# A change to a kernel

A Trainium2 kernel in raw Bass. Each change is traced through the code before it is run; then its result is given, and at the end why.

## The inputs

From the reference program:

~~~python
kernel_name = 'mk_gnn_preln_d1_gnn_r8_7c8c53'
_drawn_inputs = setup_inputs
def setup_inputs(seed: int=0):
    np.random.seed(seed)
    _w = jnp.asarray
    def _rec_inputs():
        import jax
        import jax.numpy as jnp
        _gk = jax.random.key(seed)
        x = -0.0005121 + 1.001 * jax.random.normal(jax.random.fold_in(_gk, 1), (6250, 64), jnp.float32)
        src = jax.random.randint(jax.random.fold_in(_gk, 2), (200000,), 0, 6250, jnp.int32)
        dst = jnp.minimum((6250 * jax.random.uniform(jax.random.fold_in(_gk, 3), (200000,)) ** 2.0).astype(jnp.int32), 49999)
        _o = jnp.argsort(dst, stable=True)
        src = src[_o]
        dst = dst[_o]
        edge_attr_64 = 0.000189758 + 1.00013 * jax.random.normal(jax.random.fold_in(_gk, 12), (200000, 64), jnp.float32)
        return (x, src, dst, edge_attr_64)
    x, src, dst, edge_attr_64 = _rec_inputs()
    def _L0_gnn_setup():
        import jax, jax.numpy as jnp
        import numpy as np
        N_NODES = 6250
        N_EDGES = 100000
        D_NODE = 64
        HID = 64
        N_TGT = 64
        def _init_linear(key, fan_in, fan_out):
            kw, kb = jax.random.split(key)
            bound = 1.0 / np.sqrt(fan_in)
            W = jax.random.uniform(kw, (fan_in, fan_out), minval=-bound, maxval=bound, dtype=jnp.float32)
            b = jax.random.uniform(kb, (fan_out,), minval=-bound, maxval=bound, dtype=jnp.float32)
            return (W, b)
        key = jax.random.key(seed)
        ks = jax.random.split(key, 8)
        x = jax.random.normal(ks[0], (N_NODES, D_NODE), dtype=jnp.float32)
        edge_index = jax.random.randint(ks[1], (2, N_EDGES), 0, N_NODES, dtype=jnp.int64)
        edge_attr = jax.random.normal(ks[2], (N_EDGES, HID), dtype=jnp.float32)
        u = jax.random.normal(ks[3], (1, 16), dtype=jnp.float32)
        batch = jnp.zeros((N_NODES,), dtype=jnp.int64)
        W1a, b1a = _init_linear(ks[4], D_NODE + HID, HID)
        W1b, b1b = _init_linear(ks[5], HID, HID)
        W2a, b2a = _init_linear(ks[6], D_NODE + HID, HID)
        W2b, b2b = _init_linear(ks[7], HID, N_TGT)
        return {'x': x, 'edge_index': edge_index, 'edge_attr': edge_attr, 'u': u, 'batch': batch, 'W1a': W1a, 'b1a': b1a, 'W1b': W1b, 'b1b': b1b, 'W2a': W2a, 'b2a': b2a, 'W2b': W2b, 'b2b': b2b}
    _L0_gnn_all = _L0_gnn_setup()
    _L0_gnn_in = {k: v for k, v in _L0_gnn_all.items() if k in ('u', 'W1a', 'b1a', 'W1b', 'b1b', 'W2a', 'b2a', 'W2b', 'b2b')}
    del _L0_gnn_all
    return {'x': x, 'src': src, 'dst': dst, 'edge_attr_64': edge_attr_64, 'L0_gnn_u': _L0_gnn_in['u'], 'L0_gnn_W1a': _L0_gnn_in['W1a'], 'L0_gnn_b1a': _L0_gnn_in['b1a'], 'L0_gnn_W1b': _L0_gnn_in['W1b'], 'L0_gnn_b1b': _L0_gnn_in['b1b'], 'L0_gnn_W2a': _L0_gnn_in['W2a'], 'L0_gnn_b2a': _L0_gnn_in['b2a'], 'L0_gnn_W2b': _L0_gnn_in['W2b'], 'L0_gnn_b2b': _L0_gnn_in['b2b']}
def setup_inputs(seed=0):
    import zlib
    import numpy as np
    out = dict(_drawn_inputs(seed))
    spreads = {}
    factors = {'edge_attr_64': 8.0,
     'L0_gnn_W1a': 6.748,
     'L0_gnn_b1a': 8.0,
     'L0_gnn_W1b': 2.915,
     'L0_gnn_b1b': 5.064,
     'L0_gnn_b2a': 5.473}
    for name, (base, spread) in spreads.items():
        noise = np.random.default_rng([zlib.crc32(name.encode()), seed]).standard_normal(out[name].shape)
        drawn = base * np.exp(spread * noise) if base else spread * noise
        out[name] = jnp.asarray(drawn.astype(out[name].dtype))
    for name, factor in factors.items():
        out[name] = (out[name] * factor).astype(out[name].dtype)
    return out
~~~

## The kernel

This version passes the check below. Parts that the changes do not touch are left out, as marked.

~~~python
import concourse.bass as bass
from concourse import mybir
from contextlib import ExitStack
N_NODES, D, N_EDGES = 6250, 64, 200000
# ... lines 5 to 18 stand in the diff
NODES = NT * P
# ... lines 20 to 43 stand in the diff
        def pb(name, shape, dt=f32):
            return ctx.enter_context(nc.psum_tensor(name, shape, dt))
        def sem(name):
            return ctx.enter_context(nc.semaphore(name))
        p_table = nc.dram_tensor("p_table", [NODES, D], f32).ap()
        digits = nc.dram_tensor("digits", [4, EDGES], bf16).ap()
        bases = nc.dram_tensor("bases", [1, ALL], i32).ap()
        sums = [nc.dram_tensor(f"sums{k}", [NODES, W], f32).ap() for k in range(TABLES)]
        ident = sb("ident", [P, P])
        upto = sb("upto", [P, P])
        spread = sb("spread", [4, 2, P], bf16)
        wts = sb("wts", [P, WCOLS])
# ... lines 56 to 61 stand in the diff
        xc = sb("xc", [P, NT, D])
        stat = sb("stat", [P, 3, NT])
# ... lines 64 to 93 stand in the diff
        gidx = sb("gidx", [P, RING, TPG], i32)
        grow = sb("grow", [P, RING, TPG, D])
# ... lines 96 to 100 left out
        vv = sb("vv", [P, RING, TPG, W])
        srcs_ps = [pb(f"srcs_ps{b}", [P, 512]) for b in range(2)]
        dsts_ps = [pb(f"dsts_ps{b}", [P, 512]) for b in range(2)]
        z_ps = [pb(f"z_ps{b}", [P, 512]) for b in range(2)]
        c_ps = [pb(f"c_ps{b}", [P, 512]) for b in range(2)]
        (x_in, w_in, src_in, dst_in, rows_in0, rows_in1, digits_out, bases_out, base_in, base_row_in, ptab_out,
# ... lines 107 to 117 stand in the diff
            sem(n) for n in ("h_ready", "ht_raw", "ht_ready", "ht_kept", "p_raw", "p_ready"))
        et_in, wp_in, dig_in, gathered = ([sem(f"{n}{s}") for s in range(RING)] for n in ("et_in", "wp_in", "dig_in", "gathered"))
        scattered = [sem(f"scattered{k}") for k in range(TABLES)]
        ids_ready, onehot_ready, same_ready, z_ready, zsum_ready, gidx_ready, relu_ready, comb_ready, rows_ready, groups_ended, rank_ready = (
            sem(n) for n in ("ids_ready", "onehot_ready", "same_ready", "z_ready", "zsum_ready", "gidx_ready", "relu_ready",
# ... lines 123 to 159 stand in the diff
                    for s in range(RING):
                        g = i * RING + s
                        sp.wait_ge(z_ready, done(g + 1))
                        load(s, g + RING)
                        sp.dma_start(et[0:D, s, :], e_t[:, bass.ds((g + RING) * GE, GE)]).then_inc(et_in[s], 16)
# ... lines 165 to 180 stand in the diff
                nc.gpsimd.memset(upto[:], 1.0).then_inc(consts_ready, 1)
                nc.gpsimd.iota(trash_i[:], pattern=[[0, 1]], base=TRASH, channel_multiplier=1).then_inc(consts_ready, 1)
                nc.gpsimd.iota(wlane_i[:], pattern=[[0, 1]], base=1 - D, channel_multiplier=1).then_inc(consts_ready, 1)
                nc.gpsimd.memset(spread[:], 0.0).then_inc(consts_ready, 1)
                pool.wait_ge(consts_ready, 5)
                nc.gpsimd.affine_select(out=ident[:], in_=ident[:], compare_op=ALU.not_equal, fill=1.0, base=0,
# ... lines 187 to 207 stand in the diff
                            out=grow[:, slot, k, :], out_offset=None, in_=p_table[:, :],
                            in_offset=bass.IndirectOffsetOnAxis(ap=gidx[:, slot, k:k + 1], axis=0),
# ... lines 210 to 220 stand in the diff
                            out_offset=bass.IndirectOffsetOnAxis(ap=sidx[:, slot, k:k + 1], axis=0),
# ... lines 222 to 296 stand in the diff
                    main(z_ready)
                with act.Else():
                    main(zsum_ready)
                def mlp(b, m):
                    act.wait_ge(at_raw, done(m + 1))
                    act.wait_ge(hid_raw, done(m - 1))
                    nc.scalar.activation(at_st[:, b, :], srcs_ps[b][0:W, :], ACT.Copy).then_inc(at_ready, 1)
                    act.wait_ge(hid_raw, done(m + 1))
                    act.wait_ge(res_raw, done(m - 1))
                    nc.scalar.activation(hid_st[0:D, b, :], z_ps[b][0:D, :], ACT.Relu).then_inc(hid_ready, 1)
                turns_of_two(act, mlp)
            @block.vector
            def _(dve):
                steps = [0]
                def step(ins):
# ... lines 312 to 324 stand in the diff
                mean = stat[:, 0, :].rearrange("p (t a) -> p t a", a=1).to_broadcast([P, NT, D])
                step(nc.vector.tensor_tensor(xc[:], xs[:], mean, ALU.subtract))
                step(nc.vector.tensor_tensor(sq, xc[:], xc[:], ALU.mult))
                nc.vector.tensor_reduce(stat[:, 1, :], sq, AX.X, ALU.add).then_inc(var_ready, 1)
                dve.wait_ge(std_ready, 1)
                step(nc.vector.reciprocal(stat[:, 0, :], stat[:, 2, :]))
                def norm(b, m):
# ... lines 332 to 363 stand in the diff
                step(nc.vector.tensor_scalar(basew[:], basew[:], 1.0, None, ALU.subtract))
                def compare(slot, g):
                    b = slot % 2
                    dve.wait_ge(ids_ready, done(g + 1))
                    dve.wait_ge(z_ready, done(g - RING + 1))
                    nc.vector.tensor_scalar(et[D:P, slot, :], dsts_ps[b][D:P, :], basew[D:P, bass.ds(g, 1)], None,
                                            ALU.is_equal).then_inc(onehot_ready, 1)
                    dve.wait_ge(comb_ready, done(g - 1))
                    for k in range(TPG):
                        ins = nc.vector.scalar_tensor_tensor(
# ... lines 374 to 377 left out
                    dve.wait_ge(rank_ready, (g * 2 + 1) + START)
                    nc.vector.scalar_tensor_tensor(out=pick[:, b, :], in0=rank[:, b, :], scalar=1.0,
                                                   in1=src_t[:, bass.ds(g * TPG, TPG)], op0=ALU.is_equal,
                                                   op1=ALU.mult).then_inc(rank_ready, 1)
                    dve.wait_ge(rank_ready, (g * 2 + 2) + START)
                    dve.wait_ge(groups_ended, done(g - RING + 1))
                    nc.vector.tensor_scalar(sidx[:, slot, :], pick[:, b, :], trash[:, 0:1], None, ALU.add).then_inc(same_ready, 1)
                def add(slot, turn, g):
                    b = slot % 2
# ... lines 387 to 417 stand in the diff
                    nc.vector.tensor_tensor(a_st[:, b, :, :], total[:, bass.ds(m * TPG, TPG), :], rcount, ALU.mult).then_inc(a_ready, 1)
                def result(b, m):
                    dve.wait_ge(res_raw, done(m + 1))
# ... lines 421 to 441 stand in the diff
                                 start=True, stop=True).then_inc(wc_raw, 1)
                def transposes(b, m):
                    pe.wait_ge(h_ready, done(m + 1))
                    pe.wait_ge(ht_ready, done(m - 1))
                    pe.sem_inc(pe_past, 1)
                    for k in range(TPG):
                        t = nc.tensor.transpose(srcs_ps[b][0:D, k * P:(k + 1) * P], h_st[:, b, k, :], ident[:])
                    t.then_inc(ht_raw, 1)
                def p_rows(b, m):
                    pe.wait_ge(ht_ready, done(m + 1))
                    pe.wait_ge(p_ready, done(m - 1))
                    for k in range(TPG):
# ... lines 454 to 472 stand in the diff
                def ids(slot, turn, g):
                    b = slot % 2
                    pe.wait_ge(dig_in[slot], (turn + 1) * 16)
                    pe.wait_ge(same_ready, done(g - 1))
                    nc.tensor.matmul(dsts_ps[b][:], spread[:, 1, :], dig[:, slot, :], start=True, stop=True)
                    nc.tensor.matmul(srcs_ps[b][:], spread[:, 0, :], dig[:, slot, :], start=True, stop=True).then_inc(ids_ready, 1)
                def z(slot, turn, g):
                    b = slot % 2
                    pe.wait_ge(et_in[slot], (turn + 1) * 16)
                    pe.wait_ge(wp_in[slot], (turn + 1) * 16)
                    pe.wait_ge(relu_ready, done(g - 1))
                    pe.wait_ge(onehot_ready, done(g + 1))
                    for k in range(TPG):
                        t = nc.tensor.matmul(z_ps[b][:, k * D:(k + 1) * D], et[:, slot, k * P:(k + 1) * P], wp[:, slot, :],
                                             start=True, stop=True)
                    t.then_inc(z_ready, 1)
                def combine(slot, g):
                    b = slot % 2
                    pe.wait_ge(same_ready, done(g + 1))
                    pe.wait_ge(relu_ready, done(g + 1))
                    pe.wait_ge(rows_ready, done(g - 1))
                    for k in range(TPG):
                        t = nc.tensor.matmul(c_ps[b][:, k * W:(k + 1) * W], same[:, b, k, :], rr[:, b, k, :],
                                             start=True, stop=True)
# ... lines 497 to 509 stand in the diff
                def mean_t(b, m):
                    pe.wait_ge(a_ready, done(m + 1))
                    pe.wait_ge(at_ready, done(m - 1))
                    pe.sem_inc(pe_past, 1)
                    for k in range(TPG):
                        t = nc.tensor.transpose(srcs_ps[b][0:W, k * P:(k + 1) * P], a_st[:, b, k, :], ident[:])
                    t.then_inc(at_raw, 1)
                def mlp(b, m):
# ... lines 518 to 521 left out
                    nc.tensor.matmul(z_ps[b][0:D, :], wc[:], at_st[:, b, :], start=False, stop=True).then_inc(hid_raw, 1)
                    pe.wait_ge(hid_ready, done(m + 1))
                    pe.wait_ge(res_ready, done(m - 1))
                    for k in range(TPG):
# ... lines 526 to 532 stand in the diff
    import concourse.bacc as bacc
    from concourse.bass_utils import run_bass_kernel_spmd
    more = EDGES - N_EDGES
    e_t = np.pad(np.asarray(edge_attr_64), ((0, more), (0, 0))).T
    src_p = np.pad(np.asarray(src), (0, more), constant_values=PAD_NODE)
# ... lines 538 to 550 stand in the diff
    nc = bacc.Bacc("TRN2", target_bir_lowering=False, num_devices=1)
    args = [nc.dram_tensor(n, a.shape, mybir.dt.from_np(a.dtype), kind="ExternalInput").ap() for n, a in arrays.items()]
# ... lines 553 to 556 left out
~~~

## The check

Each version is built for the chip and then run in the instruction-level simulator with its race detector on. The run must end, and the outputs must be finite and agree with the reference within bounds. A version can fail by a data race, a semaphore race, a deadlock, NaN or inf, wrong values, a read of memory that it has not written, or a refusal by the build. The simulator fills memory that was never written with NaN and refuses most reads of bytes that still belong to an earlier tile. The race detector takes semaphore waits and drains, with what follows from them, as order. Queue order serves between TensorE's matmuls and transposes, except in the row-tile case below; on another engine it does not order a compute instruction's write after an earlier compute instruction's read, whatever the distance. It also counts as data races, when nothing orders them, two engines on one PSUM bank and 32-partition quadrant, reads included; two matmuls from different row tiles of one tiling mode into one bank and quadrant; and two Pool instructions in which different Q7 cores both read or both write the same 16 partitions, the cores being counted from each operand's start partition. A wait on an engine's compute instruction covers its earlier compute instructions. Most reads of SBUF or PSUM bytes last written under another tensor's name are refused, padding included.

## Change 1, to the kernel above

~~~diff
--- before.py
+++ after.py
@@ -5,14 +5,15 @@
 P = 128
 TPG = 4
 GE = P * TPG
-RING = 4
-TURNS = -(-N_EDGES // (GE * RING))
-GROUPS = TURNS * RING
-EXTRA = 8
-ALL = GROUPS + EXTRA
+RING = 6
+GROUPS = -(-N_EDGES // GE)
+TURNS = GROUPS // RING
+LEFT = GROUPS % RING
+ROWG = 4
+ROWP = -(-(GROUPS + RING) // ROWG)
+ALL = ROWP * ROWG
 EDGES = ALL * GE
 COLS = EDGES // P
-ROWP = ALL // RING
 NT = -(-N_NODES // P)
 NT += -NT % TPG
 NTURNS = NT // TPG
@@ -20,24 +21,25 @@
 W = D + 1
 PAD_NODE = N_NODES
 TRASH = N_NODES + 1
-REUSE = 1
-TABLES = TPG * REUSE
+TABLES = 6
+LAG = -(-TABLES // TPG)
 WIN = P - D
 START = RING + 1
 EPS = 1e-5
 C_W1A_TOP = 0
 C_W1A_BOT = C_W1A_TOP + D
-C_W1B_T = C_W1A_BOT + RING * D
+C_W1B_T = C_W1A_BOT + D
 C_W2A_TOP = C_W1B_T + W
 C_W2A_BOT = C_W2A_TOP + D
 C_W2B = C_W2A_BOT + D
 WCOLS = C_W2B + D
+CHUNKS = [(0, 1)] + [(m, m + 4) for m in range(1, NTURNS, 4)]
 def done(n):
     return n + START
 def gnn_kernel(nc, x, e_t, src_col, dst_col, src_row, dst_row, weights, out):
     f32, i32, bf16 = mybir.dt.float32, mybir.dt.int32, mybir.dt.bfloat16
     ALU, ACT, AX = mybir.AluOpType, mybir.ActivationFunctionType, mybir.AxisListType
-    assert TRASH + P <= NODES
+    assert TRASH + P <= NODES and RING * TPG % TABLES == 0 and RING % 2 == 0 and NTURNS % 4 == 1
     with ExitStack() as ctx:
         def sb(name, shape, dt=f32):
             return ctx.enter_context(nc.sbuf_tensor(name, shape, dt))
@@ -56,6 +58,7 @@
         wc = sb("wc", [W, D])
         trash_i = sb("trash_i", [P, 1], i32)
         trash = sb("trash", [P, 1])
+        untrash = sb("untrash", [P, 1])
         epsb = sb("epsb", [P, 1])
         ones = sb("ones", [ROWP, P])
         xs = sb("xs", [P, NT, D])
@@ -64,30 +67,27 @@
         h_st = sb("h_st", [P, 2, TPG, D])
         ht_st = sb("ht_st", [W, 2, GE])
         ht = sb("ht", [W, NODES])
-        tab = [sb(f"tab{k}", [P, NT * W]) for k in range(4)]
+        tab = [sb(f"tab{k}", [P, NT * W]) for k in range(TABLES)]
         a_st = sb("a_st", [P, 2, TPG, W])
         at_st = sb("at_st", [W, 2, GE])
-        hid_st = sb("hid_st", [W, 2, GE])
-        sq = tab[1][:, 0:NT * D].rearrange("p (t d) -> p t d", d=D)
+        hid_st = ht_st
+        sq = tab[5][:, 0:NT * D].rearrange("p (t d) -> p t d", d=D)
         srcf = sb("srcf", [P, COLS])
         src_t = sb("src_t", [P, COLS])
-        dsti = sb("dsti", [P, COLS], i32)
+        dsti = tab[5][:, 0:COLS].bitcast(i32)
         basew = sb("basew", [P, ALL])
         base_i = sb("base_i", [P, ALL], i32)
         wlane_i = sb("wlane_i", [P, 1], i32)
         wlane = sb("wlane", [P, 1])
-        glow = sb("glow", [ROWP, 2, RING])
-        glow_i = sb("glow_i", [ROWP, RING], i32)
-        wide = sb("wide", [ROWP, RING])
+        glow = sb("glow", [ROWP, 2, ROWG])
+        glow_i = sb("glow_i", [ROWP, ROWG], i32)
+        wide = sb("wide", [ROWP, ROWG])
         wides = sb("wides", [ROWP, 1])
         fits = sb("fits", [P, 1])
         fits_i = sb("fits_i", [P, 1], i32)
         ids_i = src_t[:].bitcast(i32)
-        row_i = [sb(f"row_i{r}", [ROWP, RING * GE], i32) for r in range(2)]
-        dig_i = tab[3][0:ROWP, 0:RING * GE].bitcast(i32)
-        dig_j = tab[2][0:ROWP, 0:RING * GE].bitcast(i32)
-        dig_b = sb("dig_b", [ROWP, 4, RING * GE], bf16)
-        dstf = tab[1][0:ROWP, 0:RING * GE]
+        row_i = [tab[1 + r][0:ROWP, 0:ROWG * GE].bitcast(i32) for r in range(2)]
+        row_d = [tab[3 + r][0:ROWP, 0:ROWG * GE].bitcast(bf16).rearrange("p (d c) -> p d c", d=2) for r in range(2)]
         et = sb("et", [P, RING, GE])
         wp = sb("wp", [P, RING, D])
         dig = sb("dig", [4, RING, GE], bf16)
@@ -107,11 +107,13 @@
          res_out) = (
             sem(n) for n in ("x_in", "w_in", "src_in", "dst_in", "rows_in0", "rows_in1", "digits_out", "bases_out",
                              "base_in", "base_row_in", "ptab_out", "res_out"))
-        sums_in = [sem(f"sums_in{k}") for k in range(TABLES)]
+        sums_in = [sem(f"sums_in{c}") for c in range(len(CHUNKS))]
         rows_in = [rows_in0, rows_in1]
-        zeros_ready, consts_ready, ones_ready, digits_ready, bases_ready, wides_ready, fits_raw, flag_ready, wc_raw, wc_ready = (
-            sem(n) for n in ("zeros_ready", "consts_ready", "ones_ready", "digits_ready", "bases_ready", "wides_ready",
+        hi_ready, lo_ready = ([sem(f"{n}{r}") for r in range(2)] for n in ("hi_ready", "lo_ready"))
+        zeros_ready, consts_ready, ones_ready, src_ready, bases_ready, wides_ready, fits_raw, flag_ready, wc_raw, wc_ready = (
+            sem(n) for n in ("zeros_ready", "consts_ready", "ones_ready", "src_ready", "bases_ready", "wides_ready",
                              "fits_raw", "flag_ready", "wc_raw", "wc_ready"))
+        pool_sum = sem("pool_sum")
         dve_step, var_ready, std_ready, pool_past, pe_past = (
             sem(n) for n in ("dve_step", "var_ready", "std_ready", "pool_past", "pe_past"))
         h_ready, ht_raw, ht_ready, ht_kept, p_raw, p_ready = (
@@ -123,37 +125,55 @@
                              "comb_ready", "rows_ready", "groups_ended", "rank_ready"))
         total_ready, a_ready, at_raw, at_ready, hid_raw, hid_ready, res_raw, res_ready = (
             sem(n) for n in ("total_ready", "a_ready", "at_raw", "at_ready", "hid_raw", "hid_ready", "res_raw", "res_ready"))
+        def ended(t):
+            return 16 * (1 + len(range(t, GROUPS * TPG, TABLES)))
+        def main_loop(eng, step):
+            with eng.Fori(0, TURNS) as i:
+                for s in range(RING):
+                    step(s, i, i * RING + s)
+            for s in range(LEFT):
+                step(s, TURNS, TURNS * RING + s)
         def turns_of_two(eng, turn):
             with eng.Fori(0, NTURNS // 2) as i:
                 for b in range(2):
                     turn(b, i * 2 + b)
             if NTURNS % 2:
                 turn(0, NTURNS - 1)
+        def one_ahead(eng, first, second):
+            first(0, 0)
+            with eng.Fori(0, NTURNS // 2) as i:
+                for b in range(2):
+                    first(1 - b, i * 2 + b + 1)
+                    second(b, i * 2 + b)
+            second(0, NTURNS - 1)
         with nc.Block() as block:
             @block.sync
             def _(sp):
+                sp.dma_start(row_i[0], dst_row).then_inc(rows_in[0], 16)
                 sp.dma_start(xs[:], x.rearrange("(p t) d -> p t d", t=NT)).then_inc(x_in, 16)
-                for r, row in enumerate((dst_row, src_row)):
-                    sp.dma_start(row_i[r][:], row).then_inc(rows_in[r], 16)
+                sp.dma_start(row_i[1], src_row).then_inc(rows_in[1], 16)
                 sp.dma_start(wts[:], weights).then_inc(w_in, 16)
-                sp.dma_start(dsti[:], dst_col).then_inc(dst_in, 16)
                 for s in range(RING):
                     sp.dma_start(et[0:D, s, :], e_t[:, s * GE:(s + 1) * GE]).then_inc(et_in[s], 16)
                 sp.wait_ge(bases_ready, 1)
-                sp.dma_start(bases.rearrange("a (p r) -> (a p) r", r=RING), glow_i[:]).then_inc(bases_out, 16)
-                sp.wait_ge(digits_ready, 2)
-                sp.dma_start(digits[2:4].rearrange("r (p c) -> p r c", p=ROWP), dig_b[:, 2:4, :]).then_inc(digits_out, 16)
-                sp.wait_ge(digits_ready, 4)
-                sp.dma_start(digits[0:2].rearrange("r (p c) -> p r c", p=ROWP), dig_b[:, 0:2, :]).then_inc(digits_out, 16)
+                sp.dma_start(bases.rearrange("a (p r) -> (a p) r", r=ROWG), glow_i[:]).then_inc(bases_out, 16)
                 sp.wait_ge(bases_out, 16)
                 sp.dma_start(base_i[:], bases.to_broadcast([P, ALL])).then_inc(base_in, 16)
+                for r, at in enumerate((2, 0)):
+                    sp.wait_ge(hi_ready[r], 1)
+                    sp.wait_ge(lo_ready[r], 1)
+                    sp.dma_start(digits[at:at + 2].rearrange("d (p c) -> p d c", p=ROWP), row_d[r]).then_inc(digits_out, 16)
+                table, half = p_table.rearrange("(p t) d -> p t d", t=NT), NTURNS // 2
+                for m, n in ((0, half), (half, NTURNS)):
+                    sp.wait_ge(p_ready, done(n))
+                    sp.dma_start(table[:, m * TPG:n * TPG, :], xc[:, m * TPG:n * TPG, :]).then_inc(ptab_out, 16)
                 sp.wait_ge(base_in, 16)
                 sp.wait_ge(digits_out, 32)
+                sp.wait_ge(ptab_out, 32)
                 def load(slot, g):
                     base = sp.value_load(base_i[0:1, bass.ds(g, 1)], min_val=0, max_val=N_NODES - 1)
                     sp.dma_start(dig[:, slot, :], digits[:, bass.ds(g * GE, GE)]).then_inc(dig_in[slot], 16)
                     sp.dma_start(wp[D:P, slot, :], p_table[bass.ds(base, WIN), :]).then_inc(wp_in[slot], 16)
-                sp.wait_ge(ptab_out, 16)
                 for s in range(RING):
                     load(s, s)
                 with sp.Fori(0, TURNS) as i:
@@ -165,16 +185,23 @@
                 for s in range(RING):
                     for ring in (et_in, wp_in, dig_in):
                         sp.wait_ge(ring[s], 16 * (TURNS + 1))
-                for k in range(TABLES):
-                    sp.wait_ge(scattered[k], 16 * (GROUPS // REUSE + 1))
-                    sp.dma_start(tab[k][:], sums[k].rearrange("(p t) w -> p (t w)", t=NT)).then_inc(sums_in[k], 16)
-                sp.wait_ge(res_ready, done(NTURNS))
+                sp.wait_ge(relu_ready, done(GROUPS + 1))
+                for t in range(TABLES):
+                    sp.wait_ge(scattered[t], ended(t))
+                for c, (m, n) in enumerate(CHUNKS):
+                    for t in range(TABLES):
+                        sp.dma_start(tab[t][:, m * TPG * W:n * TPG * W],
+                                     sums[t].rearrange("(p t) w -> p (t w)", t=NT)[:, m * TPG * W:n * TPG * W]
+                                     ).then_inc(sums_in[c], 16)
                 full = N_NODES // NT
                 rest = N_NODES - full * NT
-                sp.dma_start(out[0:full * NT, :].rearrange("(p t) d -> p t d", t=NT), xc[0:full, :, :]).then_inc(res_out, 16)
+                rows = out[0:full * NT, :].rearrange("(p t) d -> p t d", t=NT)
+                for m, n in ((0, CHUNKS[-1][0]), CHUNKS[-1]):
+                    sp.wait_ge(res_ready, done(n))
+                    sp.dma_start(rows[:, m * TPG:n * TPG, :], xc[0:full, m * TPG:n * TPG, :]).then_inc(res_out, 16)
                 sp.dma_start(out[full * NT:, :].rearrange("(p t) d -> p t d", t=rest),
                              xc[full:full + 1, 0:rest, :]).then_inc(res_out, 16)
-                sp.wait_ge(res_out, 32)
+                sp.wait_ge(res_out, 48)
             @block.gpsimd
             def _(pool):
                 nc.gpsimd.memset(ident[:], 0.0).then_inc(consts_ready, 1)
@@ -187,21 +214,24 @@
                                         pattern=[[-1, P]], channel_multiplier=1).then_inc(consts_ready, 1)
                 nc.gpsimd.affine_select(out=upto[:], in_=upto[:], compare_op=ALU.is_ge, fill=0.0, base=0,
                                         pattern=[[-1, P]], channel_multiplier=1).then_inc(consts_ready, 1)
-                nc.gpsimd.affine_select(out=spread[:], in_=spread[:], compare_op=ALU.not_equal, fill=float(P), base=0,
+                nc.gpsimd.affine_select(out=spread[:], in_=spread[:], compare_op=ALU.not_equal, fill=1.0, base=0,
                                         pattern=[[-2, 2], [0, P]], channel_multiplier=1).then_inc(consts_ready, 1)
                 pool.wait_ge(consts_ready, 8)
                 nc.gpsimd.affine_select(out=spread[:], in_=spread[:], compare_op=ALU.not_equal, fill=1.0, base=-1,
                                         pattern=[[-2, 2], [0, P]], channel_multiplier=1).then_inc(consts_ready, 1)
+                nc.gpsimd.tensor_copy(trash[:], trash_i[:]).then_inc(consts_ready, 1)
+                nc.gpsimd.tensor_copy(wlane[:], wlane_i[:]).then_inc(consts_ready, 1)
+                pool.wait_ge(consts_ready, 11)
+                nc.gpsimd.tensor_scalar(untrash[:], trash[:], -1.0, None, ALU.mult).then_inc(consts_ready, 1)
                 nc.gpsimd.memset(tab[0][:], 0.0).then_inc(zeros_ready, 1)
+                nc.gpsimd.memset(ht[D:W, :], 1.0).then_inc(ones_ready, 1)
                 pool.wait_ge(zeros_ready, 1)
+                pool.wait_ge(x_in, 16)
                 for k in range(TABLES):
                     pool.dma_start(sums[k].rearrange("(p t) w -> p (t w)", t=NT), tab[0][:]).then_inc(scattered[k], 16)
-                pool.sem_inc(ht_kept, START)
-                def keep(b, m):
-                    pool.wait_ge(ht_ready, done(m + 1))
-                    nc.gpsimd.tensor_copy(ht[:, bass.ds(m * GE, GE)], ht_st[:, b, :]).then_inc(ht_kept, 1)
-                pool.wait_ge(ones_ready, 5)
-                turns_of_two(pool, keep)
+                for r in range(2):
+                    pool.wait_ge(hi_ready[r], 1)
+                    nc.gpsimd.tensor_tensor(row_d[r][:, 1, :], row_i[r], row_d[r][:, 0, :], ALU.subtract).then_inc(lo_ready[r], 1)
                 def gather(slot):
                     for k in range(TPG):
                         nc.gpsimd.indirect_dma_start(
@@ -210,11 +240,11 @@
                         ).then_inc(gathered[slot], 16)
                 def scatter(slot, turn, g):
                     for k in range(TPG):
-                        t = (slot % REUSE) * TPG + k
+                        before, t = divmod(slot * TPG + k, TABLES)
                         if k == 0:
                             pool.wait_ge(same_ready, done(g + 1))
                             pool.wait_ge(rows_ready, done(g + 1))
-                        pool.wait_ge(scattered[t], (turn * (RING // REUSE) + slot // REUSE + 1) * 16)
+                        pool.wait_ge(scattered[t], (turn * (RING * TPG // TABLES) + before + 1) * 16)
                         pool.sem_inc(pool_past, 1)
                         nc.gpsimd.indirect_dma_start(
                             out=sums[t][:, :],
@@ -222,75 +252,76 @@
                             in_=vv[:, slot, k, :], in_offset=None, compute_op=ALU.add,
                         ).then_inc(scattered[t], 16)
                     pool.sem_inc(groups_ended, 1)
-                pool.sem_inc(groups_ended, START - REUSE)
+                pool.sem_inc(groups_ended, START - LAG)
                 pool.wait_ge(flag_ready, 1)
                 fit = pool.value_load(fits_i[0:1, 0:1], min_val=0, max_val=1)
                 with pool.If(fit == 1):
-                    with pool.Fori(0, TURNS) as i:
-                        for s in range(RING):
-                            scatter(s, i, i * RING + s)
+                    main_loop(pool, scatter)
                 with pool.Else():
-                    pool.wait_ge(ptab_out, 16)
-                    pool.wait_ge(gidx_ready, done(0))
+                    pool.dma_start(dsti, dst_col).then_inc(dst_in, 16)
+                    pool.wait_ge(ptab_out, 32)
+                    pool.wait_ge(gidx_ready, done(1))
                     for s in range(RING - 1):
                         gather(s)
-                    with pool.Fori(0, TURNS) as i:
-                        for s in range(RING):
-                            g = i * RING + s
-                            pool.wait_ge(gidx_ready, done(g))
-                            pool.wait_ge(zsum_ready, done(g))
-                            pool.sem_inc(pool_past, 1)
-                            gather((s + RING - 1) % RING)
-                            scatter(s, i, g)
-                    for s in range(RING - 1):
-                        pool.wait_ge(gathered[s], 16 * TPG * (TURNS + 1))
-                    pool.wait_ge(gathered[RING - 1], 16 * TPG * TURNS)
+                    def both(slot, turn, g):
+                        pool.wait_ge(gidx_ready, done(g + 1))
+                        pool.wait_ge(zsum_ready, done(g))
+                        pool.sem_inc(pool_past, 1)
+                        gather((slot + RING - 1) % RING)
+                        scatter(slot, turn, g)
+                    main_loop(pool, both)
+                    for s in range(RING):
+                        pool.wait_ge(gathered[s], 16 * TPG * len(range(s, GROUPS + RING - 1, RING)))
+                for c, (m, n) in enumerate(CHUNKS):
+                    part = slice(m * TPG * W, n * TPG * W)
+                    pool.wait_ge(sums_in[c], 16 * TABLES)
+                    for t in (4, 5):
+                        nc.gpsimd.tensor_tensor(tab[3][:, part], tab[3][:, part], tab[t][:, part], ALU.add).then_inc(pool_sum, 1)
+                        pool.wait_ge(pool_sum, 2 * c + t - 3)
             @block.scalar
             def _(act):
                 act.dma_start(ids_i, src_col).then_inc(src_in, 16)
                 act.sem_inc(ht_ready, START)
-                act.sem_inc(p_ready, START)
+                act.sem_inc(ht_kept, START)
                 act.sem_inc(relu_ready, START)
                 act.sem_inc(rows_ready, START)
                 act.sem_inc(at_ready, START)
                 act.sem_inc(hid_ready, START)
+                for r in range(2):
+                    act.wait_ge(rows_in[r], 16)
+                    nc.scalar.activation(row_d[r][:, 0, :], row_i[r], ACT.Copy).then_inc(hi_ready[r], 1)
+                act.wait_ge(src_in, 16)
+                nc.scalar.activation(srcf[:], ids_i, ACT.Copy).then_inc(src_ready, 1)
+                act.wait_ge(src_ready, 1)
+                act.wait_ge(consts_ready, 12)
+                nc.scalar.activation(src_t[:], srcf[:], ACT.Identity, bias=untrash[:]).then_inc(src_ready, 1)
                 act.wait_ge(w_in, 16)
-                act.wait_ge(ones_ready, 1)
+                bottom = wts[0:D, C_W1A_BOT:C_W1A_BOT + D].rearrange("p (r d) -> p r d", r=1).to_broadcast([D, RING, D])
+                nc.scalar.activation(wp[0:D, :, :], bottom, ACT.Copy).then_inc(wc_ready, 1)
+                act.wait_ge(wc_raw, 1)
+                nc.scalar.activation(wc[:], c_ps[0][0:W, 0:D], ACT.Copy).then_inc(wc_ready, 1)
+                act.wait_ge(ones_ready, 5)
                 act.wait_ge(var_ready, 1)
                 nc.scalar.activation(stat[:, 2, :], stat[:, 1, :], ACT.Sqrt, bias=epsb[:], scale=1.0 / D).then_inc(std_ready, 1)
-                def p_rows(b, m):
+                def h_keep(b, m):
                     act.wait_ge(ht_raw, done(m + 1))
-                    act.wait_ge(ht_kept, done(m - 1))
                     act.wait_ge(p_raw, done(m - 1))
                     nc.scalar.activation(ht_st[0:D, b, :], srcs_ps[b][0:D, :], ACT.Relu).then_inc(ht_ready, 1)
-                def p_keep(b, m):
-                    act.wait_ge(p_raw, done(m + 1))
-                    nc.scalar.activation(xc[:, bass.ds(m * TPG, TPG), :],
-                                         z_ps[b][:, 0:TPG * D].rearrange("p (t d) -> p t d", d=D), ACT.Copy).then_inc(p_ready, 1)
-                def p_turn(b, m):
-                    p_rows(b, m)
-                    p_keep(b, m)
-                turns_of_two(act, p_turn)
-                act.wait_ge(p_ready, done(NTURNS))
-                act.dma_start(p_table.rearrange("(p t) d -> p t d", t=NT), xc[:]).then_inc(ptab_out, 16)
-                nc.scalar.activation(wp[0:D, :, :], wts[0:D, C_W1A_BOT:C_W1A_BOT + RING * D].rearrange("p (r d) -> p r d", d=D),
-                                     ACT.Copy).then_inc(wc_ready, 1)
-                act.wait_ge(wc_raw, 1)
-                nc.scalar.activation(wc[:], c_ps[0][0:W, 0:D], ACT.Copy).then_inc(wc_ready, 1)
+                    nc.scalar.activation(ht[0:D, bass.ds(m * GE, GE)], srcs_ps[b][0:D, :], ACT.Relu).then_inc(ht_kept, 1)
+                turns_of_two(act, h_keep)
                 def main(summed):
                     def relu(b, g):
                         act.wait_ge(summed, done(g + 1))
                         nc.scalar.activation(rr[:, b, :, 0:D], z_ps[b][:, 0:TPG * D].rearrange("p (t d) -> p t d", d=D),
                                              ACT.Relu).then_inc(relu_ready, 1)
+                    def step(slot, turn, g):
+                        act.wait_ge(comb_ready, done(g + 1))
+                        act.wait_ge(groups_ended, done(g - RING + 1))
+                        nc.scalar.activation(vv[:, slot, :, :], c_ps[slot % 2][:, 0:TPG * W].rearrange("p (t w) -> p t w", w=W),
+                                             ACT.Copy).then_inc(rows_ready, 1)
+                        relu((slot + 1) % 2, g + 1)
                     relu(0, 0)
-                    with act.Fori(0, TURNS) as i:
-                        for s in range(RING):
-                            g = i * RING + s
-                            act.wait_ge(comb_ready, done(g + 1))
-                            act.wait_ge(groups_ended, done(g - RING + 1))
-                            nc.scalar.activation(vv[:, s, :, :], c_ps[s % 2][:, 0:TPG * W].rearrange("p (t w) -> p t w", w=W),
-                                                 ACT.Copy).then_inc(rows_ready, 1)
-                            relu((s + 1) % 2, g + 1)
+                    main_loop(act, step)
                 act.wait_ge(flag_ready, 1)
                 fit = act.value_load(fits_i[0:1, 0:1], min_val=0, max_val=1)
                 with act.If(fit == 1):
@@ -312,13 +343,20 @@
                     steps[0] += 1
                     ins.then_inc(dve_step, 1)
                     dve.wait_ge(dve_step, steps[0])
-                for s in (h_ready, onehot_ready, same_ready, zsum_ready, gidx_ready, rank_ready, a_ready, res_ready):
+                for s in (h_ready, p_ready, onehot_ready, same_ready, zsum_ready, gidx_ready, rank_ready, a_ready, res_ready):
                     dve.sem_inc(s, START)
                 nc.vector.memset(epsb[:], EPS).then_inc(ones_ready, 1)
                 nc.vector.memset(ones[:], 1.0).then_inc(ones_ready, 1)
-                for st in (ht_st, hid_st):
-                    nc.vector.memset(st[D:W, :, :], 1.0).then_inc(ones_ready, 1)
+                nc.vector.memset(ht_st[D:W, :, :], 1.0).then_inc(ones_ready, 1)
                 nc.vector.memset(rr[:, :, :, D:W], 1.0).then_inc(ones_ready, 1)
+                dve.wait_ge(rows_in[0], 16)
+                by_group = row_i[0].rearrange("p (r c) -> p r c", r=ROWG)
+                step(nc.vector.tensor_reduce(glow[:, 0, :], by_group, AX.X, ALU.min))
+                nc.vector.tensor_copy(glow_i[:], glow[:, 0, :]).then_inc(bases_ready, 1)
+                step(nc.vector.tensor_reduce(glow[:, 1, :], by_group, AX.X, ALU.max))
+                step(nc.vector.tensor_tensor(wide[:], glow[:, 1, :], glow[:, 0, :], ALU.subtract))
+                step(nc.vector.tensor_scalar(wide[:], wide[:], float(WIN - 1), None, ALU.is_gt))
+                nc.vector.tensor_reduce(wides[:], wide[:], AX.X, ALU.add).then_inc(wides_ready, 1)
                 dve.wait_ge(x_in, 16)
                 step(nc.vector.tensor_reduce(stat[:, 0, :], xs[:], AX.X, ALU.add))
                 step(nc.vector.tensor_scalar(stat[:, 0, :], stat[:, 0, :], 1.0 / D, None, ALU.mult))
@@ -332,32 +370,16 @@
                     dve.wait_ge(ht_raw, done(m - 1))
                     rstd = stat[:, 0, bass.ds(m * TPG, TPG)].rearrange("p (t a) -> p t a", a=1).to_broadcast([P, TPG, D])
                     nc.vector.tensor_tensor(h_st[:, b, :, :], xc[:, bass.ds(m * TPG, TPG), :], rstd, ALU.mult).then_inc(h_ready, 1)
-                turns_of_two(dve, norm)
-                dve.wait_ge(rows_in[0], 16)
-                step(nc.vector.tensor_copy(dstf, row_i[0][:]))
-                by_group = dstf.rearrange("p (r c) -> p r c", r=RING)
-                step(nc.vector.tensor_reduce(glow[:, 0, :], by_group, AX.X, ALU.min))
-                nc.vector.tensor_copy(glow_i[:], glow[:, 0, :]).then_inc(bases_ready, 1)
-                step(nc.vector.tensor_reduce(glow[:, 1, :], by_group, AX.X, ALU.max))
-                for r, at in enumerate((2, 0)):
-                    dve.wait_ge(rows_in[r], 16)
-                    nc.vector.tensor_scalar(dig_i, row_i[r][:], 7, None, ALU.arith_shift_right)
-                    step(nc.vector.tensor_scalar(dig_j, row_i[r][:], P - 1, None, ALU.bitwise_and))
-                    nc.vector.tensor_copy(dig_b[:, at, :], dig_i).then_inc(digits_ready, 1)
-                    nc.vector.tensor_copy(dig_b[:, at + 1, :], dig_j).then_inc(digits_ready, 1)
-                    dve.wait_ge(digits_ready, 2 * r + 2)
-                step(nc.vector.tensor_tensor(wide[:], glow[:, 1, :], glow[:, 0, :], ALU.subtract))
-                step(nc.vector.tensor_scalar(wide[:], wide[:], float(WIN - 1), None, ALU.is_gt))
-                nc.vector.tensor_reduce(wides[:], wide[:], AX.X, ALU.add).then_inc(wides_ready, 1)
+                def p_keep(b, m):
+                    dve.wait_ge(p_raw, done(m + 1))
+                    nc.vector.tensor_copy(xc[:, bass.ds(m * TPG, TPG), :],
+                                          z_ps[b][:, 0:TPG * D].rearrange("p (t d) -> p t d", d=D)).then_inc(p_ready, 1)
+                one_ahead(dve, norm, p_keep)
                 dve.wait_ge(fits_raw, 1)
                 step(nc.vector.tensor_scalar(fits[:], c_ps[1][:, 0:1], 0.0, None, ALU.is_equal))
                 nc.vector.tensor_copy(fits_i[:], fits[:]).then_inc(flag_ready, 1)
-                dve.wait_ge(consts_ready, 9)
-                dve.wait_ge(src_in, 16)
-                nc.vector.tensor_copy(wlane[:], wlane_i[:])
-                nc.vector.tensor_copy(trash[:], trash_i[:])
-                step(nc.vector.tensor_copy(srcf[:], ids_i))
-                step(nc.vector.tensor_scalar(src_t[:], srcf[:], trash[:, 0:1], None, ALU.subtract))
+                dve.wait_ge(consts_ready, 12)
+                dve.wait_ge(src_ready, 2)
                 dve.wait_ge(base_in, 16)
                 step(nc.vector.tensor_copy(basew[:], base_i[:]))
                 step(nc.vector.tensor_scalar(basew[:], basew[:], wlane[:, 0:1], fits[:, 0:1], ALU.add, ALU.mult))
@@ -387,31 +409,33 @@
                     dve.wait_ge(z_ready, done(g + 1))
                     dve.wait_ge(gathered[slot], (turn + 1) * (16 * TPG))
                     z = z_ps[b][:, 0:TPG * D].rearrange("p (t d) -> p t d", d=D)
+                    nc.vector.tensor_copy(gidx[:, slot, :], dsti[:, bass.ds((g + RING) * TPG, TPG)]).then_inc(gidx_ready, 1)
                     nc.vector.tensor_tensor(z, z, grow[:, slot, :, :], ALU.add).then_inc(zsum_ready, 1)
-                    nc.vector.tensor_copy(gidx[:, slot, :], dsti[:, bass.ds((g + RING) * TPG, TPG)]).then_inc(gidx_ready, 1)
                 fit = dve.value_load(fits_i[0:1, 0:1], min_val=0, max_val=1)
                 with dve.If(fit == 1):
                     compare(0, 0)
-                    with dve.Fori(0, TURNS) as i:
-                        for s in range(RING):
-                            compare((s + 1) % RING, i * RING + s + 1)
+                    main_loop(dve, lambda slot, turn, g: compare((slot + 1) % RING, g + 1))
                 with dve.Else():
                     dve.wait_ge(dst_in, 16)
                     nc.vector.tensor_copy(gidx[:].rearrange("p r t -> p (r t)"), dsti[:, 0:RING * TPG]).then_inc(gidx_ready, 1)
                     compare(0, 0)
                     add(0, 0, 0)
-                    with dve.Fori(0, TURNS) as i:
-                        for s in range(RING):
-                            g = i * RING + s
-                            compare((s + 1) % RING, g + 1)
-                            add((s + 1) % RING, i + (s + 1) // RING, g + 1)
-                dve.wait_ge(sums_in[0], 16)
-                for k in range(1, TABLES):
-                    dve.wait_ge(sums_in[k], 16)
-                    step(nc.vector.tensor_tensor(tab[0][:], tab[0][:], tab[k][:], ALU.add))
+                    def compare_add(slot, turn, g):
+                        compare((slot + 1) % RING, g + 1)
+                        add((slot + 1) % RING, turn + (slot + 1) // RING, g + 1)
+                    main_loop(dve, compare_add)
                 total = tab[0][:].rearrange("p (t w) -> p t w", w=W)
-                step(nc.vector.tensor_scalar(stat[:, 1, :], total[:, :, D], 1.0, None, ALU.max))
-                step(nc.vector.reciprocal(stat[:, 2, :], stat[:, 1, :]))
+                def sum_tables(c):
+                    m, n = CHUNKS[c]
+                    part = slice(m * TPG * W, n * TPG * W)
+                    tiles = slice(m * TPG, n * TPG)
+                    dve.wait_ge(sums_in[c], 16 * TABLES)
+                    for t in (1, 2):
+                        step(nc.vector.tensor_tensor(tab[0][:, part], tab[0][:, part], tab[t][:, part], ALU.add))
+                    dve.wait_ge(pool_sum, 2 * (c + 1))
+                    step(nc.vector.tensor_tensor(tab[0][:, part], tab[0][:, part], tab[3][:, part], ALU.add))
+                    step(nc.vector.tensor_scalar(stat[:, 1, tiles], total[:, tiles, D], 1.0, None, ALU.max))
+                    step(nc.vector.reciprocal(stat[:, 2, tiles], stat[:, 1, tiles]))
                 def mean_of(b, m):
                     dve.wait_ge(at_raw, done(m - 1))
                     rcount = stat[:, 2, bass.ds(m * TPG, TPG)].rearrange("p (t a) -> p t a", a=1).to_broadcast([P, TPG, W])
@@ -421,21 +445,21 @@
                     nc.vector.tensor_tensor(xc[:, bass.ds(m * TPG, TPG), :],
                                             c_ps[b][:, 0:TPG * D].rearrange("p (t d) -> p t d", d=D),
                                             xs[:, bass.ds(m * TPG, TPG), :], ALU.add).then_inc(res_ready, 1)
+                sum_tables(0)
                 mean_of(0, 0)
-                def res_turn(b, m):
-                    mean_of(1 - b, m + 1)
-                    result(b, m)
-                with dve.Fori(0, (NTURNS - 1) // 2) as i:
-                    for b in range(2):
-                        res_turn(b, i * 2 + b)
-                if NTURNS % 2 == 0:
-                    res_turn(0, NTURNS - 2)
+                for c in range(1, len(CHUNKS)):
+                    sum_tables(c)
+                    with dve.Fori(0, 2) as i:
+                        for b in range(2):
+                            m = CHUNKS[c][0] + i * 2 + b
+                            mean_of(1 - b, m)
+                            result(b, m - 1)
                 result((NTURNS - 1) % 2, NTURNS - 1)
             @block.tensor
             def _(pe):
                 for s in (ht_raw, p_raw, ids_ready, z_ready, comb_ready, at_raw, hid_raw, res_raw):
                     pe.sem_inc(s, START)
-                pe.wait_ge(consts_ready, 9)
+                pe.wait_ge(consts_ready, 12)
                 pe.wait_ge(ones_ready, 5)
                 pe.wait_ge(w_in, 16)
                 nc.tensor.matmul(c_ps[0][0:W, 0:D], wts[0:D, C_W1B_T:C_W1B_T + W], wts[0:D, C_W2A_BOT:C_W2A_BOT + D],
@@ -454,19 +478,9 @@
                         t = nc.tensor.matmul(z_ps[b][:, k * D:(k + 1) * D], ht_st[:, b, k * P:(k + 1) * P],
                                              wts[0:W, C_W1A_TOP:C_W1A_TOP + D], start=True, stop=True)
                     t.then_inc(p_raw, 1)
-                def one_ahead(first, second):
-                    first(0, 0)
-                    with pe.Fori(0, (NTURNS - 1) // 2) as i:
-                        for b in range(2):
-                            first(1 - b, i * 2 + b + 1)
-                            second(b, i * 2 + b)
-                    if NTURNS % 2 == 0:
-                        first(1, NTURNS - 1)
-                        second(0, NTURNS - 2)
-                    second((NTURNS - 1) % 2, NTURNS - 1)
-                one_ahead(transposes, p_rows)
                 pe.wait_ge(wides_ready, 1)
                 nc.tensor.matmul(c_ps[1][:, 0:1], ones[:], wides[:], start=True, stop=True).then_inc(fits_raw, 1)
+                one_ahead(pe, transposes, p_rows)
                 pe.wait_ge(wc_ready, 2)
                 pe.wait_ge(flag_ready, 1)
                 pe.wait_ge(p_ready, done(NTURNS))
@@ -497,13 +511,12 @@
                     t.then_inc(comb_ready, 1)
                 ids(0, 0, 0)
                 z(0, 0, 0)
-                with pe.Fori(0, TURNS) as i:
-                    for s in range(RING):
-                        g = i * RING + s
-                        nxt, turn = (s + 1) % RING, i + (s + 1) // RING
-                        ids(nxt, turn, g + 1)
-                        combine(s, g)
-                        z(nxt, turn, g + 1)
+                def group(slot, turn, g):
+                    nxt, its_turn = (slot + 1) % RING, turn + (slot + 1) // RING
+                    ids(nxt, its_turn, g + 1)
+                    combine(slot, g)
+                    z(nxt, its_turn, g + 1)
+                main_loop(pe, group)
                 pe.wait_ge(relu_ready, done(GROUPS + 1))
                 pe.wait_ge(same_ready, done(GROUPS + 1))
                 pe.wait_ge(ht_kept, done(NTURNS))
@@ -526,7 +539,7 @@
                         t = nc.tensor.matmul(c_ps[b][:, k * D:(k + 1) * D], hid_st[:, b, k * P:(k + 1) * P],
                                              wts[0:W, C_W2B:C_W2B + D], start=True, stop=True)
                     t.then_inc(res_raw, 1)
-                one_ahead(mean_t, mlp)
+                one_ahead(pe, mean_t, mlp)
 def kernel(x, src, dst, edge_attr_64, L0_gnn_u, L0_gnn_W1a, L0_gnn_b1a, L0_gnn_W1b, L0_gnn_b1b, L0_gnn_W2a, L0_gnn_b2a,
            L0_gnn_W2b, L0_gnn_b2b):
     import numpy as np
@@ -538,13 +551,13 @@
     dst_p = np.pad(np.asarray(dst), (0, more), mode="edge")
     w1a, w1b, w2a, w2b = (np.asarray(w) for w in (L0_gnn_W1a, L0_gnn_W1b, L0_gnn_W2a, L0_gnn_W2b))
     b1a, b1b, b2a, b2b = (np.asarray(b)[None] for b in (L0_gnn_b1a, L0_gnn_b1b, L0_gnn_b2a, L0_gnn_b2b))
-    parts = [np.concatenate([w1a[:D], b1a])] + [w1a[D:]] * RING + [np.concatenate([w1b, b1b]).T, np.concatenate([w2a[:D], b2a]), w2a[D:],
+    parts = [np.concatenate([w1a[:D], b1a])] + [w1a[D:]] + [np.concatenate([w1b, b1b]).T, np.concatenate([w2a[:D], b2a]), w2a[D:],
                                                                   np.concatenate([w2b, b2b])]
     arrays = {
         "x": np.pad(np.asarray(x), ((0, NODES - N_NODES), (0, 0))),
         "e_t": e_t,
         "src_col": src_p.reshape(COLS, P).T, "dst_col": dst_p.reshape(COLS, P).T,
-        "src_row": src_p.reshape(ROWP, RING * GE), "dst_row": dst_p.reshape(ROWP, RING * GE),
+        "src_row": src_p.reshape(ROWP, ROWG * GE), "dst_row": dst_p.reshape(ROWP, ROWG * GE),
         "weights": np.concatenate([np.pad(p, ((0, P - len(p)), (0, 0))) for p in parts], axis=1),
     }
     arrays = {"in_" + n: np.ascontiguousarray(a) for n, a in arrays.items()}
~~~

### Trace

1. The diff in order.
- Constants: `RING = 6`, `GROUPS = 391`, `TURNS = 65`, `LEFT = 1`, `ROWG = 4`, `ROWP = 100`, `ALL = 400`, `TABLES = 6`, `LAG = 2`, `CHUNKS`, one W1A_BOT copy.
- Buffers: `untrash` is new; `tab` grows to six; `hid_st` becomes `ht_st`; `sq` and `dsti` lie in `tab[5]`, `row_i` in `tab[1..2]`, `row_d` in `tab[3..4]`.
- Semaphores: `sums_in` per chunk, `hi_ready`, `lo_ready`, `src_ready`, `pool_sum`. Helpers: `ended`, `main_loop`, shared `one_ahead`.
- Pool: spread fill 1.0, `trash`/`wlane` copies, `untrash`, `memset(ht[D:W, :])`, the low digit; `keep` is removed.
- Scalar: high digits, `srcf`, `src_t`, `h_keep` with two reads of `srcs_ps`; `p_keep` leaves.
- Vector: bases first, `p_keep`, chunked sums. Tensor: the fits matmul moves up, `one_ahead` is shared.

2. Sizes. ceil(200000/512) = 391, 65*6+1 = 391, and ceil(397/4) = 100 rows. `NT` = 52, so a table row is 52*65 = 3380 words. `row_i` needs 2048, `dsti` 1600 and `sq` 3328, so all fit. `row_d` is 4096 bf16 in 2048 words. `NTURNS` = 13 and 13 % 4 = 1; `RING * TPG % TABLES` = 24 % 6 = 0. The assertion holds. Chunks are (0,1), (1,5), (5,9), (9,13).

3. Are the digits still exact? The high digit is the value rounded to bf16; below 8192 the remainder is at most 31 and is exact in bf16. `spread` is 1.0 at p = 2r and at p = 2r+1, so high + low returns the id. Pool's subtraction waits on `hi_ready[r]`, which follows `rows_in[r]`. No wrong value arises here.

4. Constants count. Pool gives 5, 8, 9, then two copies for 11, then `untrash` for 12. The waits are 5, 8, 11 and 12. `ones_ready` gets epsb, ones, ht_st and rr from Vector plus one from Pool, 5 in all, and the only waits are for 5. The counts meet.

5. Scatter counts. Slot 5, k = 3 gives divmod(23, 6) = (3, 5), wait (turn*4+4)*16. The next turn's first use of table 5 is slot 1, k = 1: divmod(5, 6) = (0, 5), wait ((turn+1)*4+1)*16, one DMA later. `ended(0)` = 16*(1+261), for 1564 scatters over 6 tables. This matches the zeroing DMA plus each scatter.

6. The h loop is next, because `h_keep` replaces Pool's `keep`. Scalar now runs, per m:
`act.wait_ge(ht_raw, done(m + 1))`, `act.wait_ge(p_raw, done(m - 1))`, then Relu of `srcs_ps[b][0:D, :]` into `ht_st` with `ht_ready`, then Relu of the same `srcs_ps[b][0:D, :]` into `ht` with `ht_kept`. The PSUM bank therefore has two Scalar readers, and only the first signals `ht_ready`. Formerly the kept copy read `ht_st` in SBUF.

7. Which wait protects the bank from the next transpose? `transposes(b, m)` keeps `pe.wait_ge(h_ready, done(m + 1))` and `pe.wait_ge(ht_ready, done(m - 1))`. The order on Tensor is T0, T1, P0, T2, P1, T3, and so on.
- m = 0, 1: the banks are fresh, nothing is pending.
- m = 2: T2 writes `srcs_ps[0]`. It needs `ht_ready >= done(1)` = START+1, one Relu: the first Relu of turn 0. The second Relu of turn 0, which also reads `srcs_ps[0]`, counts on `ht_kept`, which T2 does not wait for.

8. Could another chain cover that second read? A wait on a later Scalar instruction would. The first Relu of turn 1 raises `ht_ready` to START+2. On Tensor that value is required by `p_rows(1, 1)` through `pe.wait_ge(ht_ready, done(m + 1))`, but P1 stands after T2. P0 before T2 requires only START+1.

9. Through Vector: T2 needs `h_ready >= done(3)`, so norm(2). Norm(2) waits `ht_raw >= done(1)` (T0), and its queue predecessor `p_keep(0)` waits `p_raw >= done(1)` (P0), which needed `ht_ready` START+1. Every branch ends at turn 0's first Relu. The wait `p_ready >= done(m-1)` in P0 asks for no count beyond the seed. Nothing names `ht_kept` until `pe.wait_ge(ht_kept, done(NTURNS))` after the main loop.

10. A middle turn, m = 7: T7 writes `srcs_ps[1]`, needs `ht_ready` START+6, the first Relu of turn 5; the kept Relu of turn 5 is open. The last, m = 12: `ht_ready` START+11 is turn 10's first Relu, with turn 10's kept Relu open. So the pair repeats from m = 2 to 12.

11. Scalar's queue being FIFO does not help: the first Relu's completion says nothing of the one behind it. The two accesses are a Tensor write and a Scalar read of one bank, partitions 0 to 63, hence the same quadrants. The Trainium skill's page "PSUM — Partial Sum Buffer" says such an overlap is not arbitrated but raises a collision error, and readers mostly get wrong data. The check counts it even without equal bytes, and here the bytes are equal.

12. Pool's `memset(ht[D:W, :])` starts at partition 64, so core 0 writes partition 64, while `memset(tab[0][:])` just before has core 4 writing partitions 64 to 79; no wait stands between. The bytes differ, and whether the check needs shared bytes is unclear. It would be of the same class.

13. Remaining places. `hid_st = ht_st`: row D keeps its ones, and the `ht_st` reads end before the mlp phase, since `p_ready >= done(NTURNS)` is waited for. `sq` in `tab[5]` is done before `flag_ready`, ahead of `dsti`. `row_i` and `row_d` are read before the table loads, via `digits_out` and the main loop's end. Chunk sums: `pool_sum` reaches 2(c+1) after t = 5, as Vector waits. `res_out` is 3*16 = 48. In the last phase `mean_t` waits `at_ready`, with a single Scalar reader, so that path stays ordered. The group spread near the end of `dst` is about 32 nodes, below 64, so the window branch is likely taken.

14. Weighing: the missing order between turn m-2's second Relu and transpose m is present on every schedule in terms of waits, and it comes before the main loop. The Pool pair is only possible. Counts, sizes and digits close. The forecast is a data race on `srcs_ps`, between the Scalar read that feeds `ht` and the Tensor transpose two turns later.

Verdict before the run: it fails with a data race (chance of passing: 5 in 100).

### Result

The version was refused by the build.

~~~text
AssertionError: tensor_tensor on nc.gpsimd: subtract with in0 dt.int32, in1 dt.bfloat16 and out dt.bfloat16 has no Pool-engine datapath: with a floating-point out the Pool engine runs only pow, or add, subtract and mult on floating-point inputs (neuron-cc: NCC_IBIR766 "the Pool engine only supports pow/add/subtract/mult for float TensorTensor", or NCC_IXCG966 / NCC_IXCG083 when in0 is a 32- or 64-bit integer); use nc.vector.tensor_tensor
  line 567, in kernel: gnn_kernel(nc, *args, out)
  line 205, in gnn_kernel: @block.gpsimd
  line 234, in _: nc.gpsimd.tensor_tensor(row_d[r][:, 1, :], row_i[r], row_d[r][:, 0, :], ALU.subtract).then_inc(lo_ready[r], 1)
~~~

## Trying a fix

The message refuses the `tensor_tensor` on `nc.gpsimd` at its line 234: a subtract with `in0` int32, `in1` bfloat16 and `out` bfloat16. With a floating-point output, Pool needs floating-point inputs. Change 1 brought in that line for the low digit; `row_i[r]` is an int32 view. Step 3 checked its arithmetic and order, not its engine. A repair can use an engine that takes the mixed dtypes. Vector does, already waits for row 0, and needs no float copy of the ids. The other printed Pool `tensor_tensor` adds fp32 tables.

The build stopped before two ordering faults. The kept Relu of steps 6 to 11 can be put ahead of the one raising `ht_ready`, which also orders `ids(0, 0, 0)`. Step 12's `ht` memset must follow the `zeros_ready` wait.

~~~diff
--- before.py
+++ after.py
@@ -225,12 +225,9 @@
                 nc.gpsimd.tensor_scalar(untrash[:], trash[:], -1.0, None, ALU.mult).then_inc(consts_ready, 1)
                 nc.gpsimd.memset(tab[0][:], 0.0).then_inc(zeros_ready, 1)
+                pool.wait_ge(zeros_ready, 1)
                 nc.gpsimd.memset(ht[D:W, :], 1.0).then_inc(ones_ready, 1)
-                pool.wait_ge(zeros_ready, 1)
                 pool.wait_ge(x_in, 16)
                 for k in range(TABLES):
                     pool.dma_start(sums[k].rearrange("(p t) w -> p (t w)", t=NT), tab[0][:]).then_inc(scattered[k], 16)
-                for r in range(2):
-                    pool.wait_ge(hi_ready[r], 1)
-                    nc.gpsimd.tensor_tensor(row_d[r][:, 1, :], row_i[r], row_d[r][:, 0, :], ALU.subtract).then_inc(lo_ready[r], 1)
                 def gather(slot):
                     for k in range(TPG):
@@ -307,6 +304,6 @@
                     act.wait_ge(ht_raw, done(m + 1))
                     act.wait_ge(p_raw, done(m - 1))
+                    nc.scalar.activation(ht[0:D, bass.ds(m * GE, GE)], srcs_ps[b][0:D, :], ACT.Relu).then_inc(ht_kept, 1)
                     nc.scalar.activation(ht_st[0:D, b, :], srcs_ps[b][0:D, :], ACT.Relu).then_inc(ht_ready, 1)
-                    nc.scalar.activation(ht[0:D, bass.ds(m * GE, GE)], srcs_ps[b][0:D, :], ACT.Relu).then_inc(ht_kept, 1)
                 turns_of_two(act, h_keep)
                 def main(summed):
@@ -358,4 +355,7 @@
                 step(nc.vector.tensor_scalar(wide[:], wide[:], float(WIN - 1), None, ALU.is_gt))
                 nc.vector.tensor_reduce(wides[:], wide[:], AX.X, ALU.add).then_inc(wides_ready, 1)
+                for r in range(2):
+                    dve.wait_ge(hi_ready[r], 1)
+                    nc.vector.tensor_tensor(row_d[r][:, 1, :], row_i[r], row_d[r][:, 0, :], ALU.subtract).then_inc(lo_ready[r], 1)
                 dve.wait_ge(x_in, 16)
                 step(nc.vector.tensor_reduce(stat[:, 0, :], xs[:], AX.X, ALU.add))
~~~

Vector raises each `lo_ready[r]` once, so Sync's counts hold; `hi_ready` depends only on row loads and Scalar, so no cycle of waits arises. A wait on `ht_ready` now covers both reads of `srcs_ps`, and the `zeros_ready` wait separates the two memsets. No space is added. The remaining risk is a later Scalar or Vector line that the build never reached, such as an int32 reduce into fp32, or another unordered pair. Success is likelier than not. Chance of passing: 74 in 100.

The patched version passed the check.

The patched version passes, which confirms that Vector accepts the mixed subtract; it was not run on a chip. The sentence of the try that Pool needs floating-point inputs for a floating-point output is too wide: the refusal is for `tensor_tensor`, while Pool's `tensor_copy(trash[:], trash_i[:])` reads int32, writes fp32 and was built. The patch cures the refusal and gives up Pool's share of the digits. No run tested the Relu swap or the moved memset alone. The swap also makes `p_rows` wait for the kept Relu; waiting on `ht_kept` in `transposes` and before `ids(0, 0, 0)` would keep that overlap.

## Why change 1 failed

The rule that decides the case is the build's own: a `subtract` in a Pool `tensor_tensor` with a floating-point output is refused when `in0` is a 32- or 64-bit integer, whatever waits stand around it. Before the change Vector made both digits with `arith_shift_right` and `bitwise_and`, so Pool had no such instruction. The Trainium skill's VectorE page gives FP32 compute with integers exact below 2^24, and these ids stay below 8192.

On a chip. The build refuses this version, so no program exists and nothing reaches a chip.

The trace in hindsight. Step 3 stopped short. It tested the digit arithmetic and the `hi_ready` wait, then closed with "No wrong value arises here", without setting down the dtypes of the three operands. The `bitcast` definitions of `row_i` and `row_d` in the diff show them.

The race of steps 6 to 11 is sound by the printed waits but was not run, since the build stopped first. Step 10 followed the transposes, up to m = 12; `ids(0, 0, 0)` then also writes `srcs_ps[0]` with the kept Relu of turn 12 open.

Step 12 called it unclear whether shared bytes are needed. The check as printed counts two Q7 cores that write the same 16 partitions, so that pair was more than the "only possible" of step 14.

Step 14 ranked only run-time faults, though a refusal by the build comes before any of them.

To carry over. When a change moves arithmetic onto Pool, write out the dtype of every input and of the output, following each `bitcast`, and check that the operation is allowed on Pool for that mix before tracing values or waits. A Pool `tensor_tensor` with a floating-point output does not run `add`, `subtract` and `mult` when `in0` is a 32- or 64-bit integer.
